# A change to a kernel

A Trainium2 kernel in raw Bass. Each change is traced through the code before it is run; then its result is given, and at the end why.

## The kernel

This version passes the check below. Parts that the changes do not touch are left out, as marked.

~~~python
import concourse.bass as bass
from concourse import mybir
from contextlib import ExitStack
from dataclasses import dataclass, field
F32 = mybir.dt.float32
BF16 = mybir.dt.bfloat16
I32 = mybir.dt.int32
ALU = mybir.AluOpType
ACT = mybir.ActivationFunctionType
AX = mybir.AxisListType.X
P = 128
BATCHES, SEQ, DIM = 8, 512, 128
QT = SEQ // P
TILES = BATCHES * QT
HEADS, HD = 16, 8
HALF_HEADS = HEADS // 2
KV0 = 4
LATENT = 32
EXPERTS = 8
FFN = 512
FCH = FFN // P
HALVES = 2
GB = BATCHES // HALVES
GT = GB * QT
TOPK = (1, 2)
SLOTS = tuple(GT * k + EXPERTS - 1 for k in TOPK)
MAXSLOTS = max(SLOTS)
EPS = 1e-5
SCALE = float(HD) ** -0.5
NEG = -3.0e38
VW = HD + 1
CW = 32
VROW = HEADS * VW + CW - VW
GROUPS = 6
RUNS_OF_Q = ((0, 3, 0, 0), (3, 2, 1, 0), (5, 1, 2, 0))
RUNS_OF_K = ((0, 3, 0, 1), (3, 2, 0, 1), (5, 1, 0, 0))
PAIRS = HEADS // 2
HALF_PAIRS = PAIRS // 2
ROWS = GROUPS * HD
MAXROWS = ROWS + 3
STACKS = 2
UNITS = (((0, 0, 0),), ((1, 0, 0),),
         ((0, 1, 0), (0, 3, 384)), ((1, 1, 0), (1, 3, 384)),
         ((0, 2, 0), (1, 2, 256)))
MASKS = {1: (2, SEQ, (0,)), 3: (2, SEQ, (0, 384)), 4: (1, 256, (0,))}
MASKS_A_QUAD = 4
C_ID, C_FIRST, C_ONE, C_RANK, C_THR, C_SLOT, C_HALF = 0, 128, 256, 264, 272, 288, 328
C_ALL = 332
M_UP, M_LOW, M_MASK_UP, M_MASK_LOW, M_TRI, MASK_COLS = 0, 128, 256, 384, 448, 576
PAIR_OF_ONES = 1.0 + 0x3F80 / 2.0 ** 23
BEHIND = 2
EXPD = 10
MAX_UNITS = sum(-(-HALF_PAIRS // (QT // (t + 1))) for t in range(QT))
FILL_SLOTS = 8
FILLS = (10.0, 11.0, 12.0, 13.0, 85.0, 95.0, 105.0, 115.0, 125.0, 135.0)
FIRST_PREP, FIRST_SCORES = 8.0, 76.0
AHEAD = (72.0, 82.0)
LAG = 3.0
LENGTHS = (37.0,) * 4 + (45.0,) * 4 + (50.0,) * 4 + (50.0,) * 4
GAP = 20.0
HURRY = (30.0,30.0)
SCATTER = ((1.8, 1.2), (1.4, 1.0))
EXPERTS_AFTER = ((6.0, 6.0), (60.0, 6.0))
SLOT = ((2.6,2.6),(4.2,2.4))
COMBINE = ((1.6, 2.0), (2.0, 1.0))
W1_COLS = (2 * FFN, FFN + FCH + DIM)
W1_RING = (4, 6)
OUT_GROUP = 2
W1_AHEAD = 10.0
DMA = 16
@dataclass
class Use:
    bank: int
    needs: list
    after: int
# ... lines 76 to 89 left out
def heads_a_bank(t):
    return SEQ // ((t + 1) * P)
class Timetable:
    def __init__(self):
        self.steps = []
    def put(self, at, kind, layer=0, b=0, x=None, y=None):
        self.steps.append(Step(kind, layer, b, x, y, at))
    def prep(self, layer, b, at, free):
        def put(after, *step):
            self.put(at + after, step[0], layer, b, *step[1:])
        put(0.0, "stats", "xn")
# ... lines 101 to 131 left out
    def maxima(self, layer, b, f, at, each):
        for t in range(QT):
            for p0 in range(0, HALF_PAIRS, heads_a_bank(t)):
                self.put(at, "max", layer, b, f, (t, p0))
                at += each
        at += 2.2
        for kind, after in (("m_hi", 0.0), ("m_mid", 1.8), ("m_park", 3.0), ("m_load", 5.2)):
            self.put(at + after, kind, layer, b, f)
        return at + 9.0
    def core(self, layer, b, at, each):
        for quad in range(4):
            for u in range(len(UNITS)):
                self.put(at, "score", layer, b, quad, u)
                at += each
            self.put(at + LAG - 1.5, "values", layer, b, quad, 0)
            self.put(at + LAG, "values", layer, b, quad, 1)
            self.put(at + LAG + 3.4, "normalise", layer, b, quad)
        at += LAG + 3.4
        self.put(at + 2.6, "turn_ctx", layer, b)
        self.put(at + 4.4, "project", layer, b)
        return at + 7.0
    def after(self, layer, b, at):
        last = b % GB == GB - 1
        if last:
            at -= HURRY[layer]
        self.put(at, "stats", layer, b, "half")
        self.put(at + 3.6, "norm", layer, b, "half")
        self.put(at + 5.6, "turn", layer, b, "half")
        self.put(at + 8.0, "logits", layer, b)
        if last:
            self.put(at + 10.0, "route", layer, b // GB)
            self.put(at + 11.0, "choose", layer, b // GB)
            self.put(at + 15.0 + 3.0 * layer, "places", layer, b // GB)
        return at + 23.0 + 4.0 * layer
    def scatter(self, layer, g, x, at, each):
        for t in range(QT * x, QT * x + QT):
            for k in range(TOPK[layer]):
                self.put(at, "scatter", layer, g, x, (t, k))
                at += each
        return at
    def combine(self, layer, g, x, at, each):
        for t in range(QT * x, QT * x + QT):
            for k in range(TOPK[layer]):
                self.put(at, "combine", layer, g, x, (t, k))
                at += each
        if layer == 1:
            self.put(at, "store", layer, g, x)
        return at
# ... lines 180 to 192 left out
def schedule():
# ... lines 194 to 196 left out
    for n, at in enumerate(FILLS):
        table.put(at, "fill", x=n)
    starts, end = [], 0.0
    for n, length in enumerate(LENGTHS):
        layer, b = n // BATCHES, n % BATCHES
        at = starts[-1] + LENGTHS[n - 1] + (GAP if n == BATCHES else 0.0) if n else FIRST_SCORES
# ... lines 203 to 211 left out
        else:
            each = min(length, LENGTHS[n - 1]) / 2 / MAX_UNITS
            table.maxima(layer, b, 0, at - MAX_UNITS * each - 11.0, each)
            table.maxima(layer, b, 1, at - 11.0, each)
        done = table.core(layer, b, at, length / 4 / len(UNITS))
        if layer == 0:
            for e in range(2):
                table.put(at + 2.0 + 16.0 * e, "load_expert", b // GB, 2 * (b % GB) + e)
        chosen = table.after(layer, b, done)
        if b % GB == GB - 1:
            g = b // GB
            for x in range(GB):
                chosen = table.scatter(layer, g, x, chosen, SCATTER[layer][g])
            end = table.experts(layer, g, max(chosen + EXPERTS_AFTER[layer][g], end + 12.0), SLOT[layer][g])
            at = end + 9.0
            for x in range(GB):
                at = table.combine(layer, g, x, at, COMBINE[layer][g])
    return sorted(table.steps, key=lambda s: s.at)
PARTS = {
    "set_ones": (("dve", 3.4),), "load_rest": (("sp", 10.0),), "fill": (("sp", 0.6),), "load_expert": (("sp", 0.5),),
    "stats": (("dve", 2.0), ("pool", 1.1)), "norm": (("pool", 1.7),), "turn": (("pe", 0.5), ("act", 0.6)),
    "q0": (("pe", 0.9), ("act", 0.6), ("dve", 0.7)), "kv0": (("pe", 0.8), ("act", 0.8), ("dve", 0.3)),
    "lat": (("pe", 0.5), ("act", 0.3)), "lat_turn": (("pe", 0.4), ("act", 0.6)), "v1": (("pe", 0.9), ("act", 0.6)),
    "rotate": (("pe", 0.9), ("dve", 0.7)), "sum": (("pool", 1.3),), "hi": (("act", 0.6), ("dve", 0.7)),
    "mid": (("act", 0.6), ("pool", 1.0)), "park": (("sp", 1.5),), "stacks": (("sp", 2.0),),
    "max": (("pe", 0.5), ("dve", 1.15)), "m_hi": (("pe", 0.2), ("act", 0.3), ("dve", 0.3)), "m_mid": (("act", 0.3), ("pool", 0.4)),
    "m_park": (("sp", 0.5),), "m_load": (("sp", 1.0),),
    "score": (("pe", 0.5), ("act", 1.0), ("pool", 0.65)), "values": (("pe", 1.1), ("act", 0.6)),
    "normalise": (("pe", 0.5), ("dve", 0.9)), "turn_ctx": (("pe", 0.5), ("act", 0.6)), "project": (("pe", 0.9), ("dve", 0.7)),
    "logits": (("pe", 0.3), ("dve", 0.2)), "route": (("dve", 1.0), ("act", 0.4)), "choose": (("dve", 6.0),),
    "places": (("pe", 0.2), ("dve", 9.0)), "scatter": (("pool", 1.0),), "fetch_w1": (("sp", 0.5),), "fetch": (("sp", 0.5),),
    "turn_rows": (("pe", 0.5), ("act", 0.6)), "first": (("pe", 1.8), ("act", 0.6), ("dve", 1.4)),
    "second": (("pe", 0.9), ("dve", 0.3), ("sp", 0.5)), "combine": (("pool", 1.0), ("dve", 0.4)), "store": (("sp", 0.5),)}
PARTS_L1 = {"first": (("pe", 0.9), ("act", 1.4)), "choose": (("dve", 11.0),), "places": (("pe", 0.2), ("dve", 11.0))}
LANDS = {"load_rest": 8.0, "fill": 5.0, "load_expert": 5.0, "park": 2.8, "stacks": 4.6, "m_park": 1.8, "m_load": 2.0, "scatter": 2.4,
         "fetch_w1": 4.6, "fetch": 3.0, "second": 2.4, "combine": 2.5}
RING_OF = {kind: "misc" for kind in ("turn", "q0", "kv0", "lat", "rotate", "lat_turn", "v1", "m_hi", "normalise", "values", "turn_ctx",
                                     "project", "logits", "places", "turn_rows", "second")}
RING_OF.update({kind: "pairs" for kind in ("max", "score", "first")})
RINGS = {"misc": (6, 7), "pairs": (0, 2, 4)}
NOT_BEFORE = ("set_ones", "load_rest", "fill", "load_expert")
XT_KINDS = ("turn", "turn_ctx")
HAND_OVER = 0.2
LATE = float("inf")
class Plan:
    def __init__(self):
        self.steps = schedule()
        self.place = {(s.kind, s.layer, s.b, s.x, s.y): s for s in self.steps}
        self.orders = {engine: [] for engine in ("pe", "act", "dve", "pool", "sp")}
        self.users = {"xt": [], "small": []}
        number = {}
        for s in self.steps:
            s.n = number.get(s.kind, 0)
            number[s.kind] = s.n + 1
        self.by_kind = {kind: self.numbered(kind) for kind in number}
        self.rings_by_number()
        self.make_orders()
        self.fill_banks()
    def parts(self, s):
        parts = (PARTS_L1 if s.layer else PARTS).get(s.kind) or PARTS[s.kind]
        if s.kind == "values":
            return parts if s.y else parts[:1]
        if s.kind == "score":
            return tuple((e, us * len(MASKS[s.y][2]) if e == "pool" else us) for e, us in parts if e != "pool" or s.y in MASKS)
        if s.kind == "second" and s.x % OUT_GROUP != OUT_GROUP - 1 and s.x != SLOTS[s.layer] - 1:
            return parts[:2]
        if s.kind == "stacks" and s.layer == 0:
            return (("sp", 3.0),)
        return parts
    def rings_by_number(self):
        turn_of = {}
        for s in self.steps:
            name, size = {"score": ("expd", EXPD), "fetch": ("fetch", 2), "turn_rows": ("turn_rows", 2), "first": ("first", 2),
                          "second": ("out", 3), "fetch_w1": (f"w1{s.layer}", W1_RING[s.layer]), "combine": ("gathered", 4)
                          }.get(s.kind, (None, 1))
            if name and (s.kind != "second" or s.x % OUT_GROUP == 0):
                k = turn_of.get(name, 0)
                s.slot, s.turn = k % size, k // size
                turn_of[name] = k + 1
    def before(self, s, n):
        return self.by_kind[s.kind][s.n - n] if s.n >= n else None
    def users_of_xt(self, s):
        if s.kind == "turn_ctx":
            return [self.of("project", s.layer, s.b)]
        if s.x == "half":
            return [self.of("logits", s.layer, s.b)]
        if s.layer == 0:
            return [self.of("q0", 0, s.b), self.of("kv0", 0, s.b)]
        return [self.of("lat", 1, s.b), self.of("rotate", 1, s.b, "q", 1)]
    def needs(self, s, engine):
        of, layer, b, x, y = self.of, s.layer, s.b, s.x, s.y
        n = layer * BATCHES + b
        def at(kind, k, *rest):
            return (self.of(kind, k // BATCHES, k % BATCHES, *rest),) if k >= 0 else ()
        def done(engine, *steps):
            return [(step, engine) for step in steps if step]
# ... lines 308 to 327 left out
        if s.kind in ("q0", "kv0"):
# ... lines 329 to 335 left out
        if s.kind in ("lat", "rotate") and x != "k" and engine == "pe":
# ... lines 337 to 339 left out
        if s.kind == "lat_turn":
            if engine == "pe":
                return done("pool", of("norm", 1, b, "lat"))
            return done("pe", of("v1", 1, b - 1), of("rotate", 1, b - 1, "k", 1)) if b else []
        if s.kind == "v1":
            return done("act", of("lat_turn", 1, b)) if engine == "pe" else done("pe", *at("values", n - 3, 3, 1))
        if s.kind == "rotate":
            if engine == "pe":
                return done("act", of("lat_turn", 1, b))
            split = ("mid", 1, b, "q") if x == "k" else ("mid", layer if b else 0, b - 1 if b else BATCHES - 1, "k")
            return done("pool", of(*split))
        if s.kind == "sum":
            return done("dve", of("rotate", 1, b, x, 1))
        if s.kind == "hi":
            return done("pool", of("sum", 1, b, x)) + done("sp", *at("park", n - 1, x)) if engine == "act" else []
        if s.kind == "mid" and engine == "act":
            return done("dve", of("hi", 1, b, x) if layer else of("q0" if x == "q" else "kv0", 0, b))
        if s.kind == "park":
            return done("pool", of("mid", layer, b, x)) + done("sp", *at("stacks", n - 2, 0), *at("stacks", n - 2, 1))
        if s.kind == "stacks":
            out = done("sp", of("park", layer, b, "q"), of("park", layer, b, "k")) + done("pe", *at("score", n - 2, 2 * x + 1, len(UNITS) - 1))
            return out + (done("dve", of("set_ones", 0, 0, 1)) if n == 1 else [])
        if s.kind == "max":
            if engine == "pe":
                return done("sp", of("stacks", layer, b, x))
            return done("pe", *at("m_hi", n - 1, x))
        if s.kind == "m_hi":
            if engine == "pe":
                return done("dve", of("max", layer, b, x, (QT - 1, HALF_PAIRS - 1)))
            return done(*(("sp", self.of_maximum(s, "m_park")) if engine == "act" else ("pool", self.of_maximum(s, "m_mid"))))
        if s.kind == "m_mid" and engine == "act":
            return done("dve", of("m_hi", layer, b, x))
        if s.kind == "m_park":
            return done("pool", of("m_mid", layer, b, x)) + done("sp", *at("m_load", n - 1, x))
        if s.kind == "m_load":
            return done("sp", of("m_park", layer, b, x), of("stacks", layer, b, x))
        if s.kind == "score":
            if engine == "pe":
                return done("sp", of("m_load", layer, b, x // 2))
# ... lines 379 to 451 left out
    def of_maximum(self, s, kind):
        return self.by_kind[kind][s.n - 1] if s.n else None
    def route_before(self, s):
        k = 2 * s.layer + s.b // GB - 1
        return [(self.of("choose", k // 2, k % 2), "dve")] if k >= 0 and s.b % GB == 0 else []
    def last_combine(self, layer, g):
        return self.of("combine", layer, g, GB - 1, (GT - 1, TOPK[layer] - 1))
    def last_first(self, s):
        return self.of("first", s.layer, s.b, min(4 * s.x + 3, SLOTS[s.layer] - 1))
    def make_orders(self):
        free = dict.fromkeys(self.orders, 0.0)
        bank_free = {bank: 0.0 for ring in RINGS.values() for bank in ring}
        queues, at_part, number, halves = {}, {}, {}, {}
        for s in self.steps:
            at_part[id(s)] = 0
            queues.setdefault((self.parts(s)[0][0], s.kind, s.x if s.kind in ("stats", "norm", "turn") else None), []).append(s)
        heads = dict.fromkeys(queues, 0)
        known = {}
        def ready(s, engine, k):
            if (id(s), k) not in known:
                at = s.at if s.kind in NOT_BEFORE else 0.0
                if k:
                    at = max(at, s.done[self.parts(s)[k - 1][0]] + HAND_OVER)
                for step, by in self.needs(s, engine):
                    if by not in step.done:
                        return LATE
                    at = max(at, step.done[by] + HAND_OVER)
                known[id(s), k] = at
            at = known[id(s), k]
            if s.kind in XT_KINDS and engine == "act" and len(self.users["xt"]) >= 3:
                for step in self.users_of_xt(self.users["xt"][-3]):
                    at = max(at, step.done.get("pe", LATE) + HAND_OVER)
            if s.kind == "stats" and engine == "dve" and len(self.users["small"]) >= 2:
                old = self.users["small"][-2]
                at = max(at, self.of("norm", old.layer, old.b, old.x).done.get("pool", LATE))
            if engine == "pe" and s.kind in RING_OF and not (s.kind == "values" and s.y) and not (s.kind == "first" and s.layer and s.x % 2):
                at = max(at, min(bank_free[bank] for bank in RINGS[RING_OF[s.kind]]) + HAND_OVER)
            return at
        left = sum(len(self.parts(s)) for s in self.steps)
        while left:
            best = None
            for (engine, kind, x), queue in queues.items():
                k = heads[engine, kind, x]
                if k == len(queue):
                    continue
                s = queue[k]
                at = max(ready(s, engine, at_part[id(s)]), free[engine])
                key = (at, s.at)
                if at < LATE and (best is None or key < best[0]):
                    best = (key, (engine, kind, x), s)
            (at, _), name, s = best
            engine, k, parts = name[0], at_part[id(s)], self.parts(s)
            heads[name] += 1
            left -= 1
            at_part[id(s)] += 1
            us = parts[k][1]
            free[engine] = at + us
            s.done[engine] = at + us + (LANDS.get(s.kind, 0.0) if engine == "sp" or (engine == "pool" and s.kind in ("scatter", "combine")) else 0.0)
            self.orders[engine].append(s)
            if k + 1 < len(parts):
                follow = (parts[k + 1][0], s.kind, "follows")
                queues.setdefault(follow, []).append(s)
                heads.setdefault(follow, 0)
            if k == 0 and s.kind in ("stats", "norm", "turn"):
                s.n = number.get(s.kind, 0)
                number[s.kind] = s.n + 1
            if s.kind in XT_KINDS and engine == "act":
                self.users["xt"].append(s)
                n = len(self.users["xt"]) - 1
                s.slot, s.turn = n % 3, n // 3
            if s.kind == "stats" and engine == "dve":
                self.users["small"].append(s)
                s.slot = s.n % 2
            self.take_bank(s, engine, at + us, bank_free, halves)
    def take_bank(self, s, engine, at, bank_free, halves):
        if s.kind not in RING_OF:
            return
        ring = RINGS[RING_OF[s.kind]]
        if engine == "pe":
            if s.kind == "values" and s.y:
                s.uses = self.of("values", s.layer, s.b, s.x, 0).uses
            elif s.kind == "first" and s.layer and s.x % 2:
                s.uses = [(self.of("first", 1, s.b, s.x - 1).uses[0][0] + 1, 1)]
# ... lines 535 to 545 left out
    def fill_banks(self):
        self.read_out, self.told, self.inside = [0] * 8, [0] * 8, [None] * 8
        for s in self.orders["pe"]:
            if s.kind == "values" and s.y:
                s.uses = self.of("values", s.layer, s.b, s.x, 0).uses
            else:
                s.uses = [self.fill(bank, s.kind != "values", banks) for bank, banks in s.uses]
    def fill(self, bank, told, banks):
        self.read_out[bank] += 1
        self.told[bank] += told
        use = Use(bank, [], self.read_out[bank], self.told[bank])
        for i in range(bank, bank + banks):
            if self.inside[i] and (self.inside[i].bank, self.inside[i].after) not in use.needs:
                use.needs.append((self.inside[i].bank, self.inside[i].after))
            self.inside[i] = use
        return use
    def order(self, engine):
        return self.orders[engine]
    def of(self, kind, layer=0, b=0, x=None, y=None):
        return self.place[kind, layer, b, x, y]
    def numbered(self, kind):
        return sorted((s for s in self.steps if s.kind == kind), key=lambda s: s.n)
def two_layers(nc, d):
    with ExitStack() as ctx:
        def sb(name, shape, dt=F32):
            return ctx.enter_context(nc.sbuf_tensor(name, shape, dt))
        def sem(name):
            return ctx.enter_context(nc.semaphore(name))
        def sems(name, n):
            return [sem(f"{name}{i}") for i in range(n)]
        plan = Plan()
        of = plan.of
        X = sb("X", [P, TILES, DIM])
# ... lines 579 to 598 left out
        values = [sb(f"values{i}", [P, QT, VROW]) for i in range(3)]
# ... lines 600 to 609 left out
        xt = [sb(f"xn_t{i}", [P, SEQ]) for i in range(3)]
# ... lines 611 to 623 left out
        logits = sb("logits", [P, GT, EXPERTS])
        R = [sb(f"route{i}", [P, GT, EXPERTS]) for i in range(6)]
# ... lines 626 to 634 left out
        psum = ctx.enter_context(nc.psum_tensor("psum", [P, 8, SEQ], F32))
        bank = [psum[:, i, :] for i in range(8)]
        def dram(name, shape, dt=F32):
            return nc.dram_tensor(name, shape, dt, kind="Internal").ap()
# ... lines 639 to 645 left out
        values_made = sem("values_made")
# ... lines 647 to 664 left out
        REST_LOADED = 15 * DMA
        W2_LOADED = EXPERTS * DMA
        ZERO_FILLED = len(FILLS) * DMA
        def batch_of(s):
            return s.layer * BATCHES + s.b
        def stack_of(s):
            return batch_of(s) % STACKS
        def stack_turn(s):
            return batch_of(s) // STACKS + 1
        def split_of(s):
            return {"q0": "q", "kv0": "k"}.get(s.kind, s.x)
        def parks_done(s):
            done = 0
            for k in range(stack_of(s), batch_of(s) + 1, STACKS):
                done += DMA * 3
            return done
        def stacks_done(name, k):
            return sum(4 * DMA if name == "k" and j < BATCHES else 2 * DMA for j in range(k % STACKS, k + 1, STACKS))
        def scores_of_earlier(s):
            k = batch_of(s) - STACKS
            return of("score", k // BATCHES, k % BATCHES, 2 * s.x + 1, len(UNITS) - 1)
        xt_users = plan.users["xt"]
        max_parks = plan.numbered("m_park")
        turns, firsts, seconds = (plan.numbered(kind) for kind in ("turn_rows", "first", "second"))
        def values_ready(layer, b):
            if layer == 0:
                return values_in, b + 1
            u = of("v1", 1, b).uses[0]
            return read[u.bank], u.after
        def values_used(layer, b):
            k = layer * BATCHES + b - 3
            return of("values", k // BATCHES, k % BATCHES, 3, 1).n // 2 + 1 if k >= 0 else 0
        def kv_of(layer, h):
            return h // (HEADS // KV0) if layer == 0 else h
        def k_of(layer, pair):
            return pair // (PAIRS // KV0) if layer == 0 else pair
        def rows_of_group(layer, q):
            return min(4, SLOTS[layer] - 4 * q)
        slots_in_order = [[(layer, g, x) for g in range(HALVES) for x in range(SLOTS[layer])] for layer in range(2)]
        def rows_sent(layer, g, x):
            return DMA * QT * (g + 1) if layer == 0 else DMA * QT * (HALVES + 2 * (g + 1))
        def gathers_made(layer, g, x):
            return of("combine", layer, g, x, (QT * x + QT - 1, TOPK[layer] - 1)).n + 1
        def stores_made(layer, g):
            out = [0, 0, 0]
            for s in plan.steps:
                if s.kind == "second" and s.x % OUT_GROUP == 0 and (s.layer, s.b) <= (layer, g):
                    out[s.slot] += DMA
            return out
        def fetches_made(layer, g):
            out = [0, 0]
            for s in plan.steps:
                if s.kind == "fetch" and (s.layer, s.b) <= (layer, g):
                    out[s.slot] += DMA
            return out
        block = ctx.enter_context(nc.Block())
        @block.sync
        def _(sp):
            def load_batch(b):
                sp.dma_start(X[:, QT * b:QT * b + QT, :], d["x"].rearrange("b (t p) d -> b p t d", p=P)[b]).then_inc(x_loaded[b], DMA)
# ... lines 725 to 730 left out
            for s in plan.order("sp"):
# ... lines 732 to 751 left out
                elif s.kind == "park":
                    out, parts = parts_out[s.x, i], parts_of[s.x][:, :, :]
                    sp.wait_ge(lo_made, s.n + 1)
                    if stack_turn(s) > 1:
                        for f in range(2):
                            sp.wait_ge(stacked[s.x, i, f], stacks_done(s.x, batch_of(s) - STACKS))
                    for row, rows, first, step in (RUNS_OF_Q if s.x == "q" else RUNS_OF_K):
                        if s.x == "k" and s.layer == 0:
# ... lines 760 to 763 left out
                elif s.kind == "stacks":
                    f = s.x
                    for name in "kq":
                        sp.wait_ge(parked[name, i], parks_done(Step("park", s.layer, s.b, name)))
                    if stack_turn(s) == 1:
                        sp.wait_ge(ones_set, 2 * (i + 1))
# ... lines 770 to 794 left out
                elif s.kind == "m_load":
                    f = s.x
                    sp.wait_ge(max_parked[f], DMA * (batch_of(s) + 1))
                    for k in range(2):
                        sp.dma_start(q_stack[i][64 * k + ROWS:64 * k + MAXROWS, f * HALF_PAIRS:(f + 1) * HALF_PAIRS, :],
# ... lines 800 to 843 left out
            for s in plan.numbered("store")[-1:]:
                sp.wait_ge(out_stored, DMA * BATCHES)
            for slot, value in enumerate(stores_made(1, 1)):
                sp.wait_ge(stored[slot], value)
# ... lines 848 to 850 left out
        def _(pool):
            for i in range(3):
                pool.memset(values[i][:, :, :], 1.0).then_inc(values_set, 1)
            pool.memset(gathered[0][:, :], 0.0).then_inc(zeroed, 1)
            pool.wait_ge(consts_loaded, 2 * DMA)
            for s in plan.order("pool"):
# ... lines 857 to 888 left out
                elif s.kind == "mid":
                    n = P if s.layer == 0 and s.x == "k" else SEQ
                    pool.wait_ge(mid_made, s.n + 1)
                    parts, rest = parts_of[s.x], rest_of[s.layer, s.x]
                    pool.tensor_tensor(parts[:, 2, 0:n], rest[:, 0:n], parts[:, 1, 0:n], ALU.subtract).then_inc(lo_made, 1)
                elif s.kind == "sum":
                    u = of("rotate", 1, s.b, s.x, 1).uses[0]
# ... lines 896 to 909 left out
                elif s.kind == "scatter":
                    g, x, (t, k) = s.b, s.x, s.y
                    if t == QT * x and k == 0:
                        pool.wait_ge(placed, s.layer * HALVES + g + 1)
                        pool.wait_ge(normed, of("norm", s.layer, g * GB + x, "half").n + 1)
                        if s.layer == 0:
                            pool.wait_ge(zero_filled, ZERO_FILLED)
# ... lines 917 to 931 left out
        def _(pe):
            def room(u):
                for n, value in u.needs:
                    pe.wait_ge(read[n], value)
# ... lines 936 to 938 left out
            for s in plan.order("pe"):
                layer, b, i = s.layer, s.b, stack_of(s)
                u = s.uses[0] if s.uses else None
                if s.kind == "turn":
                    src = xn[:, :, :] if s.x == "xn" else xn_half[:, QT * (b % GB):QT * (b % GB) + QT, :]
                    pe.wait_ge(normed, of("norm", layer, b, s.x).n + 1)
                    room(u)
                    for t in range(QT):
                        ins = pe.transpose(bank[u.bank][:, t * P:(t + 1) * P], src[:, t, :], ident)
                    ins.then_inc(full[u.bank], 1)
                elif s.kind == "q0":
# ... lines 950 to 952 left out
                    room(u)
                    pe.matmul(bank[u.bank], wq0[:, :], xt[x.slot][:, :]).then_inc(full[u.bank], 1)
                elif s.kind == "kv0":
                    src = xt[of("turn", 0, b, "xn").slot]
# ... lines 957 to 979 left out
                elif s.kind == "lat_turn":
                    pe.wait_ge(normed, of("norm", 1, b, "lat").n + 1)
                    room(u)
                    for t in range(QT):
# ... lines 984 to 992 left out
                elif s.kind == "max":
                    f, (t, p0) = s.x, s.y
                    width, n = (t + 1) * P, heads_a_bank(t)
                    if t == 0 and p0 == 0:
                        for name in "qk":
                            pe.wait_ge(stacked[name, i, f], stacks_done(name, batch_of(s)))
                    room(u)
                    both = [(bank[u.bank + k], slice(64 * k, 64 * k + 64), slice(64 * k, 64 * k + ROWS)) for k in range(2)]
# ... lines 1001 to 1017 left out
                elif s.kind == "score":
                    quad = s.x
                    if s.y == 0:
                        pe.wait_ge(stacked["m", i, quad // 2], 2 * DMA * stack_turn(s))
                    room(u)
                    for n, (x, j, off) in enumerate(UNITS[s.y]):
# ... lines 1024 to 1029 left out
                elif s.kind == "values":
                    quad = s.x
                    units = [of("score", layer, b, quad, n) for n in range(len(UNITS))]
                    place = {(x, j): (expd[units[n].slot], off) for n, unit in enumerate(UNITS) for x, j, off in unit}
                    pe.wait_ge(masked, MASKS_A_QUAD * (s.n // 2) + (MASKS_A_QUAD if s.y else 1))
                    if s.y == 0:
                        if quad == 0:
                            pe.wait_ge(*values_ready(layer, b))
                        room(u)
                    for j in ((0,), (1, 2, 3))[s.y]:
                        for c in range(4):
                            p, off = place[c // 2, j]
                            col = kv_of(layer, 4 * quad + c) * VW
                            ins = pe.matmul(bank[u.bank][CW * c:CW * c + CW, j * P:SEQ], values[b % 3][:, j, col:col + CW],
                                            p[:, c % 2, off:off + SEQ - j * P], start=(j == 0), stop=(j == QT - 1))
                    if s.y:
                        ins.then_inc(values_made, 1)
                elif s.kind == "normalise":
                    v = of("values", layer, b, s.x, 1).uses[0]
                    pe.wait_ge(read[v.bank], v.after)
                    room(u)
                    for t in range(QT):
                        ins = pe.transpose(bank[u.bank][:, t * P:(t + 1) * P], ctx_raw[:, t * P:(t + 1) * P], ident)
                    ins.then_inc(full[u.bank], 1)
                elif s.kind == "turn_ctx":
                    v = of("normalise", layer, b, 3).uses[0]
                    pe.wait_ge(read[v.bank], v.after)
                    room(u)
                    for t in range(QT):
                        ins = pe.transpose(bank[u.bank][:, t * P:(t + 1) * P], ctx_n[:, t, :], ident)
                    ins.then_inc(full[u.bank], 1)
                elif s.kind == "project":
                    x = of("turn_ctx", layer, b)
                    pe.wait_ge(read[x.uses[0].bank], x.uses[0].after)
# ... lines 1064 to 1116 left out
        def _(act):
            def copy(out, in_):
                return act.activation(out, in_, ACT.Copy)
            act.wait_ge(values_set, 3)
            act.wait_ge(consts_loaded, 2 * DMA)
            for s in plan.order("act"):
                layer, b, i = s.layer, s.b, stack_of(s)
                u = s.uses[0] if s.uses else None
                if s.kind in XT_KINDS:
                    act.wait_ge(full[u.bank], u.filled)
                    if s.turn:
                        for user in plan.users_of_xt(xt_users[3 * (s.turn - 1) + s.slot]):
                            v = user.uses[0]
                            act.wait_ge(full[v.bank], v.filled)
                    copy(xt[s.slot][:, :], bank[u.bank]).then_inc(read[u.bank], 1)
                elif s.kind in ("q0", "kv0", "hi"):
                    n, src = SEQ, exact[:, :]
                    if s.kind == "hi":
                        act.wait_ge(summed, s.n + 1)
                    else:
                        act.wait_ge(full[u.bank], u.filled)
                        src = bank[u.bank]
                    if s.kind == "kv0":
                        n, src = P, bank[u.bank][:, 0:P]
                        if values_used(0, b):
                            act.wait_ge(values_made, values_used(0, b))
                        copy(values[b % 3][:, :, 0:KV0 * VW].rearrange("p t (g w) -> p t g w", w=VW)[:, :, :, 0:HD],
                             bank[u.bank][:, P:2 * P].rearrange("p (t g d) -> p t g d", t=QT, g=KV0)).then_inc(values_in, 1)
                    x = split_of(s)
                    if batch_of(s):
                        before = Step("park", (batch_of(s) - 1) // BATCHES, (batch_of(s) - 1) % BATCHES, x)
                        act.wait_ge(parked[x, stack_of(before)], parks_done(before))
                    copy(parts_of[x][:, 0, 0:n], src).then_inc(hi_made, 1)
                elif s.kind == "mid":
                    n = P if layer == 0 and s.x == "k" else SEQ
                    if layer == 0:
                        v = of("q0" if s.x == "q" else "kv0", 0, b).uses[0]
                        act.wait_ge(read[v.bank], v.after)
                    else:
                        act.wait_ge(rest_made, of("hi", 1, b, s.x).n + 1)
                    copy(parts_of[s.x][:, 1, 0:n], rest_of[layer, s.x][:, 0:n]).then_inc(mid_made, 1)
                elif s.kind == "lat":
                    act.wait_ge(full[u.bank], u.filled)
                    if b:
                        v = of("lat_turn", 1, b - 1).uses[0]
                        act.wait_ge(full[v.bank], v.filled)
                    copy(lat_n[:, :, :], bank[u.bank][:, 0:QT * LATENT].rearrange("p (t n) -> p t n", t=QT)).then_inc(read[u.bank], 1)
                elif s.kind == "lat_turn":
                    act.wait_ge(full[u.bank], u.filled)
                    if b:
                        for user in (of("v1", 1, b - 1), of("rotate", 1, b - 1, "k", 1)):
                            v = user.uses[0]
                            act.wait_ge(full[v.bank], v.filled)
                    copy(lat_t[:, :], bank[u.bank][0:LATENT, :]).then_inc(read[u.bank], 1)
                elif s.kind == "v1":
                    act.wait_ge(full[u.bank], u.filled)
                    act.wait_ge(values_made, values_used(1, b))
                    copy(values[b % 3][:, :, 0:HEADS * VW].rearrange("p t (h w) -> p t h w", w=VW)[:, :, :, 0:HD],
                         bank[u.bank].rearrange("p (t h d) -> p t h d", t=QT, h=HEADS)).then_inc(read[u.bank], 1)
                elif s.kind == "m_hi":
                    act.wait_ge(full[u.bank], u.filled)
                    if s.n:
                        before = max_parks[s.n - 1]
                        act.wait_ge(max_parked[before.x], DMA * (batch_of(before) + 1))
                    copy(max_parts[:, 0, :], bank[u.bank][0:HALF_HEADS * QT, 0:P]).then_inc(max_hi, 1)
                elif s.kind == "m_mid":
                    v = of("m_hi", layer, b, s.x).uses[0]
                    act.wait_ge(read[v.bank], v.after)
                    copy(max_parts[:, 1, :], max_rest[:, :]).then_inc(max_mid, 1)
                elif s.kind == "score":
                    if s.n >= EXPD and s.y == 0:
                        act.wait_ge(values_made, (s.n - EXPD) // len(UNITS) + 1)
                    act.wait_ge(full[u.bank], u.filled)
                    act.activation(expd[s.slot], psum[:, u.bank:u.bank + 2, :], ACT.Exp, scale=SCALE).then_inc(read[u.bank], 1)
                elif s.kind == "values":
                    act.wait_ge(values_made, s.n // 2 + 1)
                    if s.n // 2:
                        v = plan.numbered("normalise")[s.n // 2 - 1].uses[0]
                        act.wait_ge(full[v.bank], v.filled)
                    copy(ctx_raw[:, :], bank[u.bank]).then_inc(read[u.bank], 1)
                elif s.kind == "route":
                    act.wait_ge(route_begun, s.n + 1)
                    act.activation(R[1][:, :, :], R[0][:, :, :], ACT.Exp).then_inc(route_exp, 1)
                elif s.kind == "turn_rows":
# ... lines 1201 to 1204 left out
                    n = rows_of_group(layer, s.x) * P
                    copy(rows_t[s.slot][:, 0:n], bank[u.bank][:, 0:n]).then_inc(read[u.bank], 1)
                elif s.kind == "first" and layer == 0:
                    act.wait_ge(full[u.bank], u.filled)
# ... lines 1209 to 1223 left out
        def _(dve):
            made = [0]
            def settle(ins):
                made[0] += 1
                ins.then_inc(settled, 1)
                dve.wait_ge(settled, made[0])
            def tt(out, a, b, op):
                return dve.tensor_tensor(out, a, b, op)
            def reduce(out, in_, op, negate=False):
                return dve.tensor_reduce(out=out, in_=in_, axis=AX, op=op, negate=negate)
            def set_ones(i):
                for k in range(2):
                    dve.memset(k_stack[i][64 * k + 32:64 * k + 64, :, :].bitcast(F32), PAIR_OF_ONES).then_inc(ones_set, 1)
# ... lines 1237 to 1240 left out
            for s in plan.order("dve"):
# ... lines 1242 to 1245 left out
                elif s.kind == "stats":
# ... lines 1247 to 1261 left out
                    if s.n >= 2:
                        before = plan.numbered("stats")[s.n - 2]
                        dve.wait_ge(normed, of("norm", before.layer, before.b, before.x).n + 1)
                    for t in range(QT):
                        ins = dve.bn_stats(st[:, t, :], src[:, t, :])
# ... lines 1267 to 1271 left out
                elif s.kind in ("q0", "kv0", "hi"):
# ... lines 1273 to 1281 left out
                    if s.kind == "hi":
                        tt(rest, exact[:, :], hi, ALU.subtract).then_inc(rest_made, 1)
                    else:
                        tt(rest, bank[u.bank][:, 0:n], hi, ALU.subtract).then_inc(read[u.bank], 1)
                elif s.kind == "rotate":
                    if s.y == 0:
                        dve.wait_ge(lo_made, 2 * BATCHES + 2 * b + (s.x == "k"))
                        if s.n:
                            dve.wait_ge(summed, s.n // 2)
                    dve.wait_ge(full[u.bank], u.filled)
                    tt(rot[s.y][:, :], bank[u.bank], (cos_t, sin_t)[s.y][:, :], ALU.mult).then_inc(read[u.bank], 1)
                elif s.kind == "max":
# ... lines 1294 to 1299 left out
                    reduce(neg_max[f][:, 2 * p0:2 * (p0 + n), t].rearrange("p (j k) -> p k j", k=2),
                           psum[:, u.bank:u.bank + 2, 0:n * (t + 1) * P].rearrange("p k (j n) -> p k j n", j=n),
                           ALU.max, negate=True).then_inc(read[u.bank], 1)
                elif s.kind == "m_hi":
                    dve.wait_ge(max_hi, s.n + 1)
# ... lines 1305 to 1307 left out
                elif s.kind == "normalise":
# ... lines 1309 to 1318 left out
                    tt(ctx_n[:, :, 32 * quad:32 * quad + 32].rearrange("p t (c d) -> p t c d", c=4), v4[:, :, :, 0:HD],
                       ctx_rec[:, :, :].unsqueeze(3).to_broadcast([P, QT, 4, HD]), ALU.mult).then_inc(read[u.bank], 1)
                elif s.kind == "project":
                    rows = X[:, QT * b:QT * b + QT, :]
# ... lines 1323 to 1331 left out
                elif s.kind == "route":
                    g, shape = b, [P, GT, EXPERTS]
                    m, total, vm = r_small[:, 0, :], r_small[:, 1, :], r_small[:, 3, :]
                    def wide(ap):
                        return ap.unsqueeze(2).to_broadcast(shape)
# ... lines 1337 to 1341 left out
                    settle(reduce(m, logits[:, :, :], ALU.max))
                    tt(R[0][:, :, :], logits[:, :, :], wide(m), ALU.subtract).then_inc(route_begun, 1)
                elif s.kind == "choose":
                    g, shape = b, [P, GT, EXPERTS]
                    m, total, vm = r_small[:, 0, :], r_small[:, 1, :], r_small[:, 3, :]
                    def wide(ap):
                        return ap.unsqueeze(2).to_broadcast(shape)
# ... lines 1349 to 1370 left out
                    def et(ap):
                        return ap.rearrange("p (e t) -> p e t", e=EXPERTS)
# ... lines 1373 to 1435 left out
def constants():
# ... lines 1437 to 1458 left out
    cos_t = np.tile(np.concatenate([cos, cos], 0), (HEADS, 1))
    sin_t = np.tile(np.concatenate([-sin, sin], 0), (HEADS, 1))
    return c, masks, np.ascontiguousarray(cos_t, np.float32), np.ascontiguousarray(sin_t, np.float32)
def kernel(**inputs):
# ... lines 1463 to 1482 left out
    d = {k: nc.dram_tensor(f"in_{k}", v.shape, mybir.dt.from_np(v.dtype), kind="ExternalInput").ap() for k, v in arrays.items()}
    d["out"] = nc.dram_tensor("out_0", (BATCHES, SEQ, DIM), F32, kind="ExternalOutput").ap()
# ... lines 1485 to 1488 left out
~~~

## The check

Each version is built for the chip and then run in the instruction-level simulator with its race detector on. The run must end, and the outputs must be finite and agree with the reference within bounds. A version can fail by a data race, a semaphore race, a deadlock, NaN or inf, wrong values, a read of memory that it has not written, or a refusal by the build. The simulator fills memory that was never written with NaN and refuses most reads of bytes that still belong to an earlier tile. The race detector takes semaphore waits and drains, with what follows from them, as order. Queue order serves between TensorE's matmuls and transposes, except in the row-tile case below; on another engine it does not order a compute instruction's write after an earlier compute instruction's read, whatever the distance. It also counts as data races, when nothing orders them, two engines on one PSUM bank and 32-partition quadrant, reads included; two matmuls from different row tiles of one tiling mode into one bank and quadrant; and two Pool instructions in which different Q7 cores both read or both write the same 16 partitions, the cores being counted from each operand's start partition. A wait on an engine's compute instruction covers its earlier compute instructions. Most reads of SBUF or PSUM bytes last written under another tensor's name are refused, padding included.

## Change 1, to the kernel above

~~~diff
--- before.py
+++ after.py
@@ -56,9 +56,9 @@
 FIRST_PREP, FIRST_SCORES = 8.0, 76.0
 AHEAD = (72.0, 82.0)
 LAG = 3.0
-LENGTHS = (37.0,) * 4 + (45.0,) * 4 + (50.0,) * 4 + (50.0,) * 4
-GAP = 20.0
-HURRY = (30.0,30.0)
+LENGTHS = (36.0,) * 4 + (44.0,) * 8 + (38.0,) * 4
+GAP = 0.0
+HURRY = ((30.0, 30.0), (0.0, 30.0))
 SCATTER = ((1.8, 1.2), (1.4, 1.0))
 EXPERTS_AFTER = ((6.0, 6.0), (60.0, 6.0))
 SLOT = ((2.6,2.6),(4.2,2.4))
@@ -153,7 +153,7 @@
     def after(self, layer, b, at):
         last = b % GB == GB - 1
         if last:
-            at -= HURRY[layer]
+            at -= HURRY[layer][b // GB]
         self.put(at, "stats", layer, b, "half")
         self.put(at + 3.6, "norm", layer, b, "half")
         self.put(at + 5.6, "turn", layer, b, "half")
@@ -229,20 +229,21 @@
     return sorted(table.steps, key=lambda s: s.at)
 PARTS = {
     "set_ones": (("dve", 3.4),), "load_rest": (("sp", 10.0),), "fill": (("sp", 0.6),), "load_expert": (("sp", 0.5),),
-    "stats": (("dve", 2.0), ("pool", 1.1)), "norm": (("pool", 1.7),), "turn": (("pe", 0.5), ("act", 0.6)),
-    "q0": (("pe", 0.9), ("act", 0.6), ("dve", 0.7)), "kv0": (("pe", 0.8), ("act", 0.8), ("dve", 0.3)),
-    "lat": (("pe", 0.5), ("act", 0.3)), "lat_turn": (("pe", 0.4), ("act", 0.6)), "v1": (("pe", 0.9), ("act", 0.6)),
-    "rotate": (("pe", 0.9), ("dve", 0.7)), "sum": (("pool", 1.3),), "hi": (("act", 0.6), ("dve", 0.7)),
-    "mid": (("act", 0.6), ("pool", 1.0)), "park": (("sp", 1.5),), "stacks": (("sp", 2.0),),
-    "max": (("pe", 0.5), ("dve", 1.15)), "m_hi": (("pe", 0.2), ("act", 0.3), ("dve", 0.3)), "m_mid": (("act", 0.3), ("pool", 0.4)),
+    "stats": (("dve", 1.6), ("pool", 1.1)), "norm": (("pool", 1.7),), "turn": (("pe", 0.55), ("act", 0.52)),
+    "q0": (("pe", 0.9), ("act", 0.52), ("dve", 0.62)), "kv0": (("pe", 1.1), ("act", 0.45), ("dve", 0.22)),
+    "lat": (("pe", 0.8), ("act", 0.2)), "lat_turn": (("pe", 0.6), ("act", 0.52)), "v1": (("pe", 1.2), ("act", 0.52)),
+    "rotate": (("pe", 0.95), ("dve", 0.62)), "sum": (("pool", 1.3),), "hi": (("act", 0.55), ("dve", 0.75)),
+    "mid": (("act", 0.55), ("pool", 1.1)), "park": (("sp", 1.5),), "stacks": (("sp", 2.0),),
+    "max": (("pe", 0.35), ("dve", 1.15)), "m_hi": (("pe", 0.2), ("act", 0.2), ("dve", 0.2)), "m_mid": (("act", 0.25), ("pool", 0.45)),
     "m_park": (("sp", 0.5),), "m_load": (("sp", 1.0),),
-    "score": (("pe", 0.5), ("act", 1.0), ("pool", 0.65)), "values": (("pe", 1.1), ("act", 0.6)),
-    "normalise": (("pe", 0.5), ("dve", 0.9)), "turn_ctx": (("pe", 0.5), ("act", 0.6)), "project": (("pe", 0.9), ("dve", 0.7)),
-    "logits": (("pe", 0.3), ("dve", 0.2)), "route": (("dve", 1.0), ("act", 0.4)), "choose": (("dve", 6.0),),
-    "places": (("pe", 0.2), ("dve", 9.0)), "scatter": (("pool", 1.0),), "fetch_w1": (("sp", 0.5),), "fetch": (("sp", 0.5),),
-    "turn_rows": (("pe", 0.5), ("act", 0.6)), "first": (("pe", 1.8), ("act", 0.6), ("dve", 1.4)),
-    "second": (("pe", 0.9), ("dve", 0.3), ("sp", 0.5)), "combine": (("pool", 1.0), ("dve", 0.4)), "store": (("sp", 0.5),)}
-PARTS_L1 = {"first": (("pe", 0.9), ("act", 1.4)), "choose": (("dve", 11.0),), "places": (("pe", 0.2), ("dve", 11.0))}
+    "score": (("pe", 0.27), ("act", 0.95), ("pool", 0.65)), "values": (("pe", 1.2), ("act", 0.52)),
+    "normalise": (("pe", 0.5), ("dve", 0.5)), "turn_ctx": (("pe", 0.55), ("act", 0.52)), "project": (("pe", 1.1), ("dve", 0.62)),
+    "logits": (("pe", 0.8), ("dve", 0.15)), "route": (("dve", 0.6), ("act", 0.3)), "choose": (("dve", 3.6),),
+    "places": (("pe", 0.2), ("dve", 5.2)), "scatter": (("pool", 1.0),), "fetch_w1": (("sp", 0.5),), "fetch": (("sp", 0.5),),
+    "turn_rows": (("pe", 0.5), ("act", 0.52)), "first": (("pe", 1.8), ("act", 0.52), ("dve", 1.35)),
+    "second": (("pe", 0.9), ("dve", 0.24), ("sp", 0.5)), "combine": (("pool", 1.0), ("dve", 0.35)), "store": (("sp", 0.5),)}
+PARTS_L1 = {"first": (("pe", 0.9), ("act", 1.2)), "choose": (("dve", 6.8),), "places": (("pe", 0.2), ("dve", 6.4))}
+PARTS_MAX = ((("pe", 0.55), ("dve", 1.15)), (("pe", 0.38), ("dve", 1.15)), (("pe", 0.25), ("dve", 0.88)), (("pe", 0.3), ("dve", 1.15)))
 LANDS = {"load_rest": 8.0, "fill": 5.0, "load_expert": 5.0, "park": 2.8, "stacks": 4.6, "m_park": 1.8, "m_load": 2.0, "scatter": 2.4,
          "fetch_w1": 4.6, "fetch": 3.0, "second": 2.4, "combine": 2.5}
 RING_OF = {kind: "misc" for kind in ("turn", "q0", "kv0", "lat", "rotate", "lat_turn", "v1", "m_hi", "normalise", "values", "turn_ctx",
@@ -252,6 +253,7 @@
 NOT_BEFORE = ("set_ones", "load_rest", "fill", "load_expert")
 XT_KINDS = ("turn", "turn_ctx")
 HAND_OVER = 0.2
+TURNED = 0.5
 LATE = float("inf")
 class Plan:
     def __init__(self):
@@ -269,8 +271,10 @@
         self.fill_banks()
     def parts(self, s):
         parts = (PARTS_L1 if s.layer else PARTS).get(s.kind) or PARTS[s.kind]
+        if s.kind == "max":
+            return PARTS_MAX[s.y[0]]
         if s.kind == "values":
-            return parts if s.y else parts[:1]
+            return (("pe", 1.45), *parts[1:]) if s.y else (("pe", 0.95),)
         if s.kind == "score":
             return tuple((e, us * len(MASKS[s.y][2]) if e == "pool" else us) for e, us in parts if e != "pool" or s.y in MASKS)
         if s.kind == "second" and s.x % OUT_GROUP != OUT_GROUP - 1 and s.x != SLOTS[s.layer] - 1:
@@ -478,9 +482,9 @@
                     at = max(at, step.done[by] + HAND_OVER)
                 known[id(s), k] = at
             at = known[id(s), k]
-            if s.kind in XT_KINDS and engine == "act" and len(self.users["xt"]) >= 3:
+            if s.kind in XT_KINDS and engine == "pe" and len(self.users["xt"]) >= 3:
                 for step in self.users_of_xt(self.users["xt"][-3]):
-                    at = max(at, step.done.get("pe", LATE) + HAND_OVER)
+                    at = max(at, step.done.get("pe", LATE) - TURNED)
             if s.kind == "stats" and engine == "dve" and len(self.users["small"]) >= 2:
                 old = self.users["small"][-2]
                 at = max(at, self.of("norm", old.layer, old.b, old.x).done.get("pool", LATE))
@@ -515,7 +519,7 @@
             if k == 0 and s.kind in ("stats", "norm", "turn"):
                 s.n = number.get(s.kind, 0)
                 number[s.kind] = s.n + 1
-            if s.kind in XT_KINDS and engine == "act":
+            if s.kind in XT_KINDS and engine == "pe":
                 self.users["xt"].append(s)
                 n = len(self.users["xt"]) - 1
                 s.slot, s.turn = n % 3, n // 3
~~~

### Trace

1. The hunks in order.
   - LENGTHS, GAP and HURRY: nominal times only. HURRY becomes a pair per layer.
   - `after`: indexes `HURRY[layer][b // GB]`.
   - PARTS, PARTS_L1 and PARTS_MAX: modelled durations per engine.
   - TURNED: a new constant, 0.5.
   - `parts`: "max" takes `PARTS_MAX[s.y[0]]`, and "values" gets durations for each half.
   - `ready`: the guard on the three `xt` slots moves from the ACT part to the PE part of "turn" and "turn_ctx".
   - Recording `users["xt"]`, `s.slot` and `s.turn` moves from ACT order to PE order.
   - No tensor, semaphore, shape or engine instruction changes directly. All five queue orders, and the choices of bank and slot, may change.

2. Indices. LENGTHS has 4+8+4 = 16 entries, which fits `n = 0..15`. `HURRY[layer][b // GB]` with GB = 4 gives 0 or 1, which fits the pairs. A "max" step carries `y = (t, p0)` with t in 0..3, and PARTS_MAX has 4 entries. Each starts with "pe" then "dve", the same engines as PARTS["max"], so the queue key `self.parts(s)[0][0]` stays "pe". For values, `(("pe", 1.45), *parts[1:])` keeps the ACT part, and y = 0 has PE only, as before. The engine lists of every rewritten PARTS row match the old ones. No instruction is dropped.

3. Starts. Batch 0 scores at 76, then 112, 148, 184, 220, 264, 308, 352. Layer 1 is at 396, 440, 484, 528, 572, 610, 648, 686. Does any kind change its table order, since waits such as `lo_made, 2 * BATCHES + 2 * b + ...` count on layer 0 first? With AHEAD taken as the prep lead, prep of (0,7) lies near 352-72 = 280 and prep of (1,0) near 396-82 = 314. The order holds. The exact lines of the prep call are left out.

4. Maxima. For n = 4, `each` comes from min(44,36): f = 1 spans 209 to 227. For n = 5, f = 0 starts at 264-22-11 = 231. For n = 12, min(38,44) = 38 makes f = 1 span 561 up to 580, and n = 13 f = 0 starts at 610-19-11 = 580. The last f = 1 item is at 580 minus `each`, so there is no inversion. "m_hi" of n = 12 f = 1 is at 582.2 and the next one at 601.2. `s.n` stays aligned with (batch, f) in order.

5. Core across the removed gap. Batch (0,7) has scores from 352 to 396, its last values at 399, normalise at 402.4, turn_ctx at 405 and project at 406.8. Batch (1,0) has its first scores at 396, its first values at 396+11+1.5 = 408.5 and normalise at 413.4. This is the same relation as between any two neighbouring batches, so counts such as `values_made, s.n // 2 + 1` keep their order. Values pairs stay y = 0 then y = 1 within a quad and quads stay apart by at least 9, so `s.n // 2` is right.

6. The "half" steps. Core ends at start + length + 6.4 + 7. For layer 0, b = 2 gives 197.4 and b = 3 gives 233.4-30 = 203.4. Then b = 6 gives 365.4 and b = 7 gives 409.4-30 = 379.4. For layer 1, b = 3 gives 585.4-0 and b = 4 gives 623.4. Then b = 6 gives 699.4 and b = 7 gives 737.4-30 = 707.4. All ascend. Routes at 213.4, 389.4, 595.4 and 717.4 ascend too.

7. Combine against prep. Layer 0 group 0: scatter starts at 226.4 and ends near 255, experts end near 321, and combine starts near 330. Prep of (1,0) is at 314, which is earlier than its data. Does this break it? `ready` returns LATE when `by not in step.done`, so a step cannot enter a queue order before a listed producer. Under the old times the prep was not nominally early (424-82 = 342 against a combine start near 334). Between the heads of different queues the table time of these steps is only a tie-break, and the particular stats dependency is in a left-out part.

8. The slot guard, main question: does assigning `xt` slots by PE order let ACT overwrite a slot still being read? PE turn number n is admitted only when `step.done.get("pe", LATE) - TURNED` is finite for the users of number n-3. Subtracting 0.5 from inf leaves inf, so the users of n-3 must already be in the PE order. The kernel then makes ACT do
   `for user in plan.users_of_xt(xt_users[3 * (s.turn - 1) + s.slot])` and `act.wait_ge(full[v.bank], v.filled)`.
   For n = 3: slot 0, turn 1, index 0. For n = 7: slot 1, turn 2, index 4. Each is exactly n-3. Nothing depends on the modelled 0.5, because the real wait stands before `copy(xt[s.slot]...)`.

9. ACT order can differ from PE order, because "turn" and "turn_ctx" have separate follow queues. Suppose n = 4 is copied before n = 3. They use slots 1 and 0, and each waits on its own predecessor's users. Can n be copied before n-3? PE turn n follows the users of n-3 on PE, and those users read what ACT copied for n-3, so they need that copy first. Reversal in one slot is impossible.

10. Deadlock through those waits: ACT at the copy of n waits for PE users that stand before PE turn n. ACT also waits for PE turn n itself through `full[u.bank], u.filled`. PE instructions before turn n were admitted only with their ACT producers already in the order. Each engine's queue is therefore a subsequence of one global topological order, and the added edges point backwards in it. The old version had the ACT part wait for the same PE users.

11. Do all users wait on a `full` count that PE increments? q0 shows `then_inc(full[u.bank], 1)`. logits, project, kv0, lat and rotate have their increments in left-out lines, but the set of users is unchanged. rotate q 1 follows rotate q 0 in the same PE kind queue, and matmuls complete in program order by the Trainium skill's TensorE page. One count therefore covers both readers.

12. Can the planner find `best` None? A turn held back by number n-3 needs that turn's readers to be admissible. q0 of batch b waits on parks of b-1, these on stacks of b-3, and these on scores of b-5. With 36 to 44 per batch and a lead of 72, those scores are far behind. turn_ctx is followed by project and "half" by logits. No printed chain closes a circle.

13. Banks. `fill_banks` walks the PE order afresh and builds `needs` and `filled`, so a changed bank choice carries its own `room(u)` waits. A bank passes from reader to PE by `read`, so readers on ACT and DVE cannot meet another writer in the same bank and quadrant. How `take_bank` picks is partly left out, but it takes its time values from the same model.

14. xn_half reuse is now tighter. Layer 1 group 0 scatter starts at 585.4+27 = 612.4 with 8 items of 1.4, so x = 0 ends near 623.6. Norm half of batch 4 is at 627, where it used to come well after all of group 0. If that norm waits on scatters of x = 0, the scatter must precede it on Pool. It does so in the table, but the admission list for norm is in left-out lines. x = 1 ends near 635, against norm of b = 5 at about 665. Every x keeps scatter first. The `logits` rewrite of b = 4 at 631 follows choose at 596 and places at 603.

15. Layer 1 experts: group 0 starts near 717 and ends near 881, while group 1 takes max(772, 893). Slot order and expert weight order are those of before, and group 1 scatter at 734 still overlaps group 0 experts as it did. DRAM hazards keep their waits.

16. Weighing: no certain fault appears. The riskiest new access is the ACT copy into `xt[s.slot]` under PE-order numbering. It is closed by `act.wait_ge(full[v.bank], v.filled)` over the users of index `3 * (s.turn - 1) + s.slot`, which sit earlier on PE. What remains is a dependency missing from the hidden `needs` that the tighter timetable could expose, most likely as a deadlock. The forecast is a pass.

Verdict before the run: it passes the check (chance of passing: 80 in 100).

### Result

The version failed with a data race.

~~~text
RaceCondition: Single-core race (core 0)
WRITE(values0) without proper synchronization with prior op READ(values0) which is PE instruction #3068, but this WRITE is only synchronized with PE instructions through #3064.
Prior Instruction I-9193 :  PE Matmult out=[dt.float32@psum_set+396416:[[4096, 32], [1, 384]]] in=[dt.float32@scratch_set+8704:[[10240, 128], [1, 384]], dt.float32@values0_set+194:[[668, 128], [1, 32]]] start_tensor_calc=False stop_tensor_calc=False tile_size=(128, 32) tile_position=(0, 96) 
Current Instruction I-18798 : ACT Activation wait:S[values_made]>=24 out=[dt.float32@values0_set:[[668, 128], [167, 4], [9, 16], [1, 8]]] in=[dt.float32@psum_set+3584:[[4096, 128], [1, 512]], 0, 1, 0] func=ActivationFunctionType.Copy  update:S[bank_read7]++1
  Fi
~~~

## Why change 1 failed

Another version passed the same check. Against the failing version (the hunks that bear on the fault; 3 others are left out):

~~~diff
--- before.py
+++ after.py
@@ -1044,7 +1045,7 @@
                         for c in range(4):
                             p, off = place[c // 2, j]
                             col = kv_of(layer, 4 * quad + c) * VW
-                            ins = pe.matmul(bank[u.bank][CW * c:CW * c + CW, j * P:SEQ], values[b % 3][:, j, col:col + CW],
+                            ins = pe.matmul(bank[u.bank][CW * c:CW * c + CW, j * P:SEQ], values[batch_of(s) % 3][:, j, col:col + CW],
                                             p[:, c % 2, off:off + SEQ - j * P], start=(j == 0), stop=(j == QT - 1))
                     if s.y:
                         ins.then_inc(values_made, 1)
@@ -1144,7 +1145,7 @@
                         n, src = P, bank[u.bank][:, 0:P]
                         if values_used(0, b):
                             act.wait_ge(values_made, values_used(0, b))
-                        copy(values[b % 3][:, :, 0:KV0 * VW].rearrange("p t (g w) -> p t g w", w=VW)[:, :, :, 0:HD],
+                        copy(values[batch_of(s) % 3][:, :, 0:KV0 * VW].rearrange("p t (g w) -> p t g w", w=VW)[:, :, :, 0:HD],
                              bank[u.bank][:, P:2 * P].rearrange("p (t g d) -> p t g d", t=QT, g=KV0)).then_inc(values_in, 1)
                     x = split_of(s)
                     if batch_of(s):
@@ -1175,7 +1176,7 @@
                 elif s.kind == "v1":
                     act.wait_ge(full[u.bank], u.filled)
                     act.wait_ge(values_made, values_used(1, b))
-                    copy(values[b % 3][:, :, 0:HEADS * VW].rearrange("p t (h w) -> p t h w", w=VW)[:, :, :, 0:HD],
+                    copy(values[batch_of(s) % 3][:, :, 0:HEADS * VW].rearrange("p t (h w) -> p t h w", w=VW)[:, :, :, 0:HD],
                          bank[u.bank].rearrange("p (t h d) -> p t h d", t=QT, h=HEADS)).then_inc(read[u.bank], 1)
                 elif s.kind == "m_hi":
                     act.wait_ge(full[u.bank], u.filled)
~~~

The copies pick a buffer with `values[b % 3]`, where `b` restarts at 0 in layer 1. The wait counts batches across both layers: `k = layer * BATCHES + b - 3`.

For layer 1, b = 0, k is 5, so `values_used` gives 5·4 + 3 + 1 = 24, the message's `S[values_made]>=24`. That frees batch 5's buffer, values[2]. The copy writes values[0], last read by batch 6, whose quads end at count 28.

The prior read fits. Offset 194 is 167 + 27, so j = 1 and column 27, which in layer 0 is quad 3. The batch is not printed; batch 6 is likely. Likely too, #3064 closes v1's own matmuls, which `full` covers, and the values matmuls come just behind.

With `GAP = 20.0`, v1 probably stood behind those reads on PE, so `full` covered them. The change, with `GAP = 0.0` among its new times, likely moved it ahead.

The three hunks with `values[batch_of(s) % 3]` cure the fault: batch 8 takes values[2], whose last reader is batch 5, exactly what 24 covers. The kv0 edit changes no index, since it serves layer 0.

The rule is the checker's, that a compute write needs waits or drains, with what follows from them, covering another engine's earlier read. The Trainium skill's architecture page says engines run in parallel and unsynchronised access is a real hazard, so the result on a chip could be wrong.

The trace in hindsight. Step 5 went wrong at the layer boundary: "This is the same relation as between any two neighbouring batches". That holds for the wait counts but not for the buffer, because `b % 3` jumps from 7 % 3 = 1 to 0 instead of 2.

No step visited `values`, although `values_used`, the v1 copy and the values matmul are all printed. Tabulating batch, buffer and wait gives batch 8 writing values[0] while waiting for 5. It also gives batch 9 writing values[1], last read by batch 7, while waiting for 6; that second exposure was not run.

Step 3 already had the lead to expose it: prep of (1,0) near 314, while batch 6's last values are tabled at 308 + 44 + 3 = 355. Step 12 used that lead only for stacks.

Step 10's ordering argument shows absence of deadlock, not that a wait names the right reader.

Step 4's ordering conclusion stands.

To carry over. When a change moves one phase's work closer to the previous phase, tabulate for every rotating buffer the index written, its last reader and the count waited for, across the boundary. An index that restarts per layer beside a wait that counts across layers agrees only if the layer's batch count is a multiple of the ring.
